# A change to a kernel

A Trainium2 kernel in raw Bass for eight cores. Each change is traced through the code before it is run; then its result is given, and at the end why.

## The inputs

From the reference program:

~~~python
kernel_name = 'mk_macaron_d2_jaxref_r8_9ea596'
~~~

The reference program's inputs, by name, type and shape, before any split over the cores:

~~~text
L0_attn_x: float32 [32, 256, 128]
L0_attn_w_qkv: float32 [384, 128]
L0_attn_w_proj: float32 [128, 128]
L0_attn_b_proj: float32 [128]
L0_ffn_W_r: float32 [128, 128]
L0_ffn_W_k: float32 [128, 128]
L0_ffn_W_v: float32 [128, 128]
L0_ffn_mu_r: float32 [128]
L0_ffn_mu_k: float32 [128]
L1_attn_W_qkv: float32 [128, 3072]
L1_attn_b_qkv: float32 [3072]
L1_attn_W_out: float32 [1024, 128]
L1_attn_b_out: float32 [128]
L1_ffn_weight: float32 [128, 128]
L1_ffn_alpha: float32 [1]
L1_ffn_bias: float32 [128]
~~~

## The kernel

This version passes the check below. Parts that the changes do not touch are left out, as marked.

~~~python
from contextlib import ExitStack
import numpy as np
import concourse.bass as bass
import concourse.mybir as mybir
from concourse.bass_utils import run_bass_kernel_spmd
F32 = mybir.dt.float32
F32R = mybir.dt.float32r
ALU = mybir.AluOpType
ACT = mybir.ActivationFunctionType
AX_X = mybir.AxisListType.X
CORES = 8
BATCH, S, C = 32, 256, 128
NB = BATCH // CORES
P = 128
J = S // P
H, D = 16, 64
HD = H * D
# ... lines 18 to 20 left out
PG = PAIRS // G
VW = 96
ATTN0_SCALE = float(1.0 / np.sqrt(8.0).astype(np.float32))
# ... lines 24 to 38 stand in the diff
    if value > 0:
        eng.wait_ge(sem, value)
class Pair:
# ... lines 42 to 50 left out
def macaron_kernel(nc, x_in, w_qkv0, w_proj0, b_proj0, W_r, W_k, W_v, mu_r, mu_k,
                   W_qkv1, b_qkv1, W_out1, b_out1, w_tern, alpha, bias_tern, pos_t, x_out):
    ctx = ExitStack()
    with ctx:
        def sb(name, shape, dt=F32):
            return ctx.enter_context(nc.sbuf_tensor(name, shape, dt))
        def sem(name):
            return ctx.enter_context(nc.semaphore(name))
        def sems(prefix, names):
            return {n: sem(f"{prefix}_{n}") for n in names.split()}
        x = sb("x", [P, NB, J, C])
        ident, ones = sb("ident", [P, P]), sb("ones", [P, P])
        stats = sb("stats", [P, NB, J, 6])
        moments = sb("moments", [P, NB, J, 2])
        var_eps, rstd = sb("var_eps", [P, NB, J]), sb("rstd", [P, NB, J])
        minus_half = sb("minus_half", [P, J])
        w_raw = sb("w_raw", [P, 8, P])
        FR, FK, FV, WQ, WK, WV, WP, TW = range(8)
        wT = sb("wT", [P, 8, P])
        wr_prev, wk_prev = sb("wr_prev", [P, P]), sb("wk_prev", [P, P])
        w_A = sb("w_A", [P, P])
        mu_rows = sb("mu_rows", [2, P])
        mu = sb("mu", [P, 4])
        bqkv_rows = sb("bqkv_rows", [3 * PAIRS, P])
# ... lines 75 to 81 stand in the diff
        work = sb("work", [P, NB, WORK])
# ... lines 83 to 90 stand in the diff
        wout = sb("wout", [P, PAIRS, C])
        bqkv = sb("bqkv", [P, 3, PAIRS])
        bqk = bqkv[:, 0:2]
# ... lines 94 to 104 left out
        outputs = sb("outputs", [P, 4 * HD])
# ... lines 106 to 108 left out
        banks = [ctx.enter_context(nc.psum_tensor(f"bank{i}", [P, 512], F32)) for i in range(8)]
        def halves(b, w=C):
            return banks[b][:, 0:J * w].rearrange("p (j c) -> p j c", j=J)
        def two(ap):
            return ap.rearrange("p (j c) -> p j c", j=J)
# ... lines 114 to 122 left out
        x_flat = x[:, :, :, :].rearrange("p b j c -> p b (j c)")
        N_CONSTS = 4
        MU_BANK, FR_BANK, FKV_BANK, ATTN0_BANK, TERN_BANK, BQKV_BANK = 2, 6, 3, 3, 3, 3
# ... lines 126 to 165 left out
        def setup_pe(pe):
# ... lines 167 to 171 left out
            for i, k in enumerate((FK, FV)):
                mm = pe.transpose(banks[FKV_BANK][:, i * P:(i + 1) * P], w_raw[:, k, :], ident[:, :])
# ... lines 174 to 176 left out
        def zeros_act(act):
            act.wait_ge(u["consts_ready"], N_CONSTS)
            act.activation(q_rest[:, 1].rearrange("p i (h c) -> p (i h) c", c=P),
                           ones[:, :].unsqueeze(1).to_broadcast([P, PAIRS * J, P]), ACT.Copy,
                           scale=0.0).then_inc(u["attn1_zeroed"], 1)
        def setup_dve(dve):
# ... lines 183 to 187 left out
            for out, share in ((wT[:, FR, :], mu[:, 0:1]), (wr_prev[:, :], mu[:, 2:3])):
                dve.tensor_scalar(out, banks[FR_BANK][:, 0:P], share, None, ALU.mult).then_inc(u["ffn_w_ready"], 1)
        def setup_act(act):
            act.wait_ge(u["mu_ready"], 3)
            act.wait_ge(u["ffn_wT_ready"], 2)
            for out, share in ((wT[:, FK, :], mu[:, 1:2]), (wk_prev[:, :], mu[:, 3:4])):
                act.activation(out, banks[FKV_BANK][:, 0:P], ACT.Copy, scale=share).then_inc(u["ffn_w_ready"], 1)
            act.activation(wT[:, FV, :], banks[FKV_BANK][:, P:2 * P], ACT.Copy, scale=0.25).then_inc(u["ffn_w_ready"], 1)
        N_FFN_W = 5
        def attn0_w_pe(pe):
            pe.wait_ge(u["attn0_w_loaded"], 16 * 2)
            pe.wait_ge(u["ffn_w_ready"], N_FFN_W)
            pe.matmul(banks[ATTN0_BANK][:, 0:P], w_raw[:, WQ, :], w_raw[:, WK, :], start=True, stop=True)
# ... lines 201 to 210 stand in the diff
        def attn0_w_act(act):
            at = banks[ATTN0_BANK]
            act.wait_ge(u["attn0_wT_ready"], 1)
            act.activation(w_A[:, :], at[:, 0:P], ACT.Copy, scale=ATTN0_SCALE).then_inc(u["attn0_w_ready"], 1)
            act.copy(wT[:, WV:WP + 1, :].rearrange("p k c -> p (k c)"), at[:, P:3 * P]).then_inc(u["attn0_w_ready"], 1)
        def tern_abs_dve(dve):
            dve.wait_ge(u["tern_w_loaded"], 16 * 2)
            dve.tensor_reduce(tern[:, 0:1], w_raw[:, TW, :], AX_X, ALU.add,
                              apply_absolute_value=True).then_inc(u["tern_abs"], 1)
        def tern_w_dve(dve):
            at = banks[TERN_BANK]
            count = [0]
            def chained(ins):
                count[0] += 1
# ... lines 225 to 238 stand in the diff
        PIECE = 512
        PIECES = 3 * HD // PIECE
# ... lines 241 to 246 left out
        def w1_hi_act(i):
            def run(act):
                cols, (hi, _) = w1_piece(i)
                act.wait_ge(u["attn1_w_loaded"], 16)
                act.copy(hi, w1_raw[:, cols]).then_inc(u["w1_hi"], 1)
            return run
        def w1_lo(i):
            def run(eng):
                cols, (hi, lo) = w1_piece(i)
                eng.wait_ge(u["w1_hi"], i + 1)
                eng.tensor_tensor(lo, w1_raw[:, cols], hi.bitcast(F32), ALU.subtract).then_inc(u["w1_lo"], 1)
            return run
        def v_ones_pool(pool):
            pool.memset(v1[:, :, :, D:VW], 1.0).then_inc(u["v_ones"], 1)
        def bqkv_pe(pe):
            pe.wait_ge(u["tern_w_ready"], 1)
            pe.wait_ge(u["attn1_b_loaded"], 16 * 4)
            pe.transpose(banks[BQKV_BANK][:, 0:3 * PAIRS], bqkv_rows[:, :],
                         ident[0:3 * PAIRS, 0:3 * PAIRS]).then_inc(u["bqkv_T_ready"], 1)
        def bqkv_act(act):
            act.wait_ge(u["bqkv_T_ready"], 1)
            act.copy(bqkv[:, :, :].rearrange("p z i -> p (z i)"),
                     banks[BQKV_BANK][:, 0:3 * PAIRS]).then_inc(u["bqk_ready"], 1)
        def bv_rows_pe(pe):
            pe.wait_ge(u["bqk_ready"], 1)
            for i in range(PAIRS):
                mm = pe.matmul(banks[BQKV_BANK][:, P:2 * P], bqkv[:, 2, i:i + 1].to_broadcast([P, P]), wout[:, i, :],
                               start=(i == 0), stop=(i == PAIRS - 1))
            mm.then_inc(u["bv_rows_ready"], 1)
        def bout_dve(dve):
            dve.wait_ge(u["bias_loaded"], 16 * 3)
            dve.wait_ge(u["bv_rows_ready"], 1)
# ... lines 279 to 287 stand in the diff
        def ln_moments(dve, q, s):
            for j in range(J):
                dve.wait_ge(q["stats"], J * s + j + 1)
                dve.bn_aggr(moments[:, s, j, :], stats[:, s, j, :]).then_inc(q["moments"], 1)
        def ln_deviation(pool, q, s):
            pool.wait_ge(q["moments"], J * (s + 1))
            pool.tensor_scalar(var_eps[:, s, :], moments[:, s, :, 1], EPS, None, ALU.add).then_inc(q["var_ready"], 1)
            pool.wait_ge(q["var_ready"], s + 1)
            pool.tensor_tensor(rstd[:, s, :], var_eps[:, s, :], minus_half[:, :], ALU.pow).then_inc(q["rstd"], 1)
        def ln_normalise(dve, q, s):
            dve.wait_ge(q["rstd"], s + 1)
            for j in range(J):
# ... lines 300 to 306 stand in the diff
            for j in range(J):
                pe.wait_ge(q["xn_ready"], J * s + j + 1)
                mm = pe.transpose(out[:, j, :], xn[:, s, j, :], ident[:, :])
            mm.then_inc(q["t_ready"], 1)
        CHAIN_BANKS = ([(0, 1)] * 5, [(4, 6)] * 5, [(7, 7)] * 5, [(5, 5)] * AWAY + [(7, 7)] * (5 - AWAY))
        def bank_a(s, at):
            return banks[CHAIN_BANKS[s][at][0]][:, 0:S]
        def bank_b(s, at):
            return banks[CHAIN_BANKS[s][at][1]][:, S:2 * S]
        def shared(s, at):
            return CHAIN_BANKS[s][at][0] == CHAIN_BANKS[s][at][1]
        def enter_banks(pe, s, at):
            if s == 3 and at == AWAY:
# ... lines 320 to 331 stand in the diff
                    turn_tokens(eng, q, s, two(bank_a(s, at)))
                elif step == "keys":
# ... lines 334 to 337 left out
                    eng.matmul(bank_a(s, at), wk_prev[:, :], xT[:, s, 0:S], start=False, stop=True).then_inc(q["k_ready"], 1)
                elif step == "gates":
                    if shared(s, at):
                        eng.wait_ge(q["relu_ready"], s + 1)
                    for j in range(J):
                        eng.matmul(two(bank_b(s, at))[:, j, :], xT[:, s, 1 + j::J], wT[:, FR, :], start=True, stop=False)
                        mm = eng.matmul(two(bank_b(s, at))[:, j, :], xT[:, s, j:S:J], wr_prev[:, :], start=False, stop=True)
                    mm.then_inc(q["r_ready"], 1)
                elif step == "values":
                    eng.wait_ge(q["kact_ready"], s + 1)
                    for j in range(J):
                        mm = eng.matmul(two(bank_a(s, at))[:, j, :], kact[:, s, j::J], wT[:, FV, :], start=True, stop=True)
# ... lines 350 to 365 left out
            def dve(eng, step, s):
# ... lines 367 to 380 left out
                elif step == "branch":
                    eng.wait_ge(q["gate_ready"], s + 1)
                    eng.wait_ge(q["kv_ready"], s + 1)
                    eng.scalar_tensor_tensor(out=branch[:, s, :], in0=gate[:, s, :], scalar=1.0, in1=bank_a(s, at),
                                             op0=ALU.add, op1=ALU.mult).then_inc(q["branch_ready"], 1)
                elif step == "update":
                    update(eng, s)
            def update(eng, s):
                eng.wait_ge(q["branch_ready"], s + 1)
                eng.tensor_tensor(x_flat[:, s, :], x_flat[:, s, :], branch[:, s, :],
                                  ALU.add).then_inc(q["updated"], 1)
            def pool(eng, step, s):
# ... lines 393 to 396 left out
                else:
                    update(eng, s)
# ... lines 399 to 408 stand in the diff
                    enter_banks(eng, s, at)
                    turn_tokens(eng, q, s, two(bank_a(s, at)))
                elif step == "queries":
# ... lines 412 to 414 left out
                    eng.matmul(bank_b(s, at), w_A[:, :], xT[:, s, 1:1 + S], start=True, stop=True).then_inc(q["xA_ready"], 1)
                elif step == "values":
                    for c in range(J):
                        mm = eng.matmul(two(bank_a(s, at))[:, c, :], xT[:, s, 1 + c * P:1 + (c + 1) * P], wT[:, WV, :],
                                        start=True, stop=True)
                    mm.then_inc(q["v_ready"], 1)
                elif step == "scores":
                    eng.wait_ge(q["xA_copied"], s + 1)
                    if shared(s, at):
                        eng.wait_ge(q["v_copied"], s + 1)
                    for j in range(J):
# ... lines 426 to 451 stand in the diff
                if step == "turned":
                    eng.wait_ge(q["t_ready"], s + 1)
                    eng.copy(in_order(xT[:, s, 1:1 + S]), two(bank_a(s, at))).then_inc(q["xT_ready"], 1)
                elif step == "queries":
                    eng.wait_ge(q["xA_ready"], s + 1)
                    if shared(s, at):
                        eng.wait_ge(q["v_ready"], s + 1)
                    eng.copy(xA[:, s, :], bank_b(s, at)).then_inc(q["xA_copied"], 1)
# ... lines 460 to 480 stand in the diff
                    ln_stats(eng, q, s)
                elif step == "moments":
                    ln_moments(eng, q, s)
                elif step == "normalise":
                    ln_normalise(eng, q, s)
                elif step == "maxima":
# ... lines 487 to 495 stand in the diff
                    eng.tensor_tensor(x_flat[:, s, :], x_flat[:, s, :], bank_b(s, at), ALU.add).then_inc(q["updated"], 1)
            def pool(eng, step, s):
                if step == "deviation":
                    ln_deviation(eng, q, s)
                elif step == "normalise":
                    ln_normalise(eng, q, s)
# ... lines 502 to 515 stand in the diff
                    eng.wait_ge(q["xT_ready"], s + 1)
                    for j in range(J):
                        mm = eng.matmul(two(bank_b(s, at))[:, j, :], xT[:, s, 1 + j * P:1 + (j + 1) * P], wT[:, TW, :],
                                        start=True, stop=True)
                    mm.then_inc(q["y_ready"], 1)
            def act(eng, step, s):
                eng.wait_ge(q["t_ready"], s + 1)
                eng.copy(xT[:, s, 1:1 + S], bank_a(s, at)).then_inc(q["xT_ready"], 1)
            def dve(eng, step, s):
                if step == "stats":
                    eng.wait_ge(before["updated"], s + 1)
# ... lines 527 to 550 stand in the diff
            def act(eng, step, s):
                eng.wait_ge(q["t_ready"], s + 1)
# ... lines 553 to 559 stand in the diff
                elif step == "normalise":
                    ln_normalise(eng, q, s)
# ... lines 562 to 565 left out
            def pool(eng, step, s):
                if step == "deviation":
                    ln_deviation(eng, q, s)
                elif step == "normalise":
                    ln_normalise(eng, q, s)
                elif step == "bias":
                    if s == 0:
                        eng.wait_ge(u["bout_ready"], 1)
                    add_bias(eng, q, s, bout_b)
            return dict(plan=[PLAN] * NB, pe=pe, act=act, dve=dve, pool=pool)
# ... lines 576 to 582 stand in the diff
        layer_sems = (f_a, a_b, f_c, t_d, s_e)
        layers = (ffn_layer(0, f_a, None), attn0_layer(1, a_b, f_a), ffn_layer(2, f_c, a_b), tern_layer(3, t_d, f_c),
# ... lines 585 to 591 left out
        Q_BANK, K_BANK, MAX_BANK, MISC, S_BANK, O_BANK = 0, 1, 2, 3, (4, 5), 6
        LAST_BANK = (Q_BANK, K_BANK)
# ... lines 594 to 621 left out
        def last_normed(t):
            if PAIRS - 1 in (last_output(t, 0) or ()):
                return NB - 1
            use = misc_use(t, 0)
            return use[2] if use and use[:2] == ("output", OUT_LAST) else None
        STAGE = {"keys": 0, "queries": 0, "sums": 0, "split keys": 0, "split queries": 0, "rest of keys": 0,
                 "rest of queries": 1, "place again": 1, "maxima 0": 3, "maxima 1": 3, "turn maxima": 3,
# ... lines 629 to 640 stand in the diff
            if name in ("misc 0", "misc 1"):
                use, last = misc_use(t, int(name[-1])), last_output(t, int(name[-1]))
# ... lines 643 to 650 left out
            if name == "deviation":
                return last_normed(t) is not None
            if name in ("bias", "store"):
# ... lines 654 to 659 stand in the diff
            use = misc_use(t, int(name[-1]))
            if engine == "pe":
                if use is None:
                    return PART_US["pe", "outputs"] * len(last_output(t, int(name[-1])))
                return MISC_US[use[0]] * (2 if use[:2] == ("output", OUT_LAST) else 1)
# ... lines 665 to 678 stand in the diff
        def misc_ready(engine, t, place):
            use, last = misc_use(t, place), last_output(t, place)
# ... lines 681 to 688 left out
            if engine == "dve" and what == "tern project":
                return max(misc_done("pe", use), done("pool", "bias", t.n - 1))
            if engine != "pe":
# ... lines 692 to 698 stand in the diff
                return max(free_at, misc_done("act", ("turn", TG - 1, b)))
            if what == "tern turn":
                return max(free_at, done("dve", "normalise", (b + 2) * PAIRS + NORMALISE_AT))
            return max(free_at, misc_done("act", ("tern turn", 0, b)))
        def part_ready(engine, name, t):
# ... lines 704 to 711 left out
                return done("dve", "misc 0", n)
            if name == "bias":
# ... lines 714 to 724 stand in the diff
            if name == "split keys":
                return max(done("dve", "sums", n), done("pe", "scores 1", n - PAIRS))
# ... lines 727 to 730 left out
            if name == "rest of queries":
                return done("act", "split queries", n)
# ... lines 733 to 739 stand in the diff
            if engine == "dve" and name[:6] == "maxima":
                return max(done("pe", name, n), done("pe", "turn maxima", n - 2))
# ... lines 742 to 753 stand in the diff
                           done("pe", "weigh odd" if name[-1] == "1" else "weigh even", n - 2))
            if name == "weigh even":
# ... lines 756 to 760 left out
        ATTN0_W, TERN_W, SPLITS, BIASES, ZEROS = range(NB, NB + 5)
# ... lines 762 to 768 left out
                 ("sp", "place again"), ("sp", "place maxima"), ("sp", "store")]
        LOOP = NB + 5
# ... lines 771 to 794 stand in the diff
        ready = [*STARTS, *LOADED] + [0.0] * len(PARTS)
        ended, part_end, misc_end, pe_us = {}, {}, {}, []
        def passed(s, layer, step):
            return (layer, step) not in {planned[::2][:2] for planned in chain_plan[s][place[s]:]}
        def could_begin(s):
            layer, engine, step = chain_plan[s][place[s]][:3]
            if s >= LOOP:
# ... lines 802 to 813 stand in the diff
                       act=("misc 0", "exp 0", "exp 1", "turned maxima", "split queries", "misc 1", "split keys"),
                       dve=("rest of queries", "maxima 0", "maxima 1", "norm", "misc 0", "normalise", "sums", "misc 1"),
                       pool=("rest of keys", "deviation", "bias"), sp=("place again", "place maxima", "store"))
        def order(s):
            layer, engine, step = chain_plan[s][place[s]][:3]
# ... lines 819 to 821 left out
        while any(place[s] < len(chain_plan[s]) for s in range(CHAINS)):
            begins = {s: could_begin(s) for s in range(CHAINS) if place[s] < len(chain_plan[s])}
            soonest = min(begins, key=begins.get)
            engine = chain_plan[soonest][place[soonest]][1]
            s = min((s for s in begins if chain_plan[s][place[s]][1] == engine
                     and begins[s] <= begins[soonest] + (LEAD[s] if s < LOOP else SLACK)), key=order)
            begin = begins[s]
# ... lines 829 to 833 left out
            if s >= LOOP:
                part_end[engine, step, layer] = begin + us
                if step[:4] == "misc":
                    use = misc_use(Pair(layer), int(step[-1])) or (
# ... lines 838 to 845 left out
        at, seen = 0.0, False
        for k, (begin, s, layer, step) in enumerate(chain_steps["pe"]):
# ... lines 848 to 903 left out
                    eng.wait_ge(layer_sems[AWAY - 1]["updated"], NB)
# ... lines 905 to 1101 left out
                    eng.tensor_tensor(x[:, b], x[:, b], halves(MISC), ALU.add).then_inc(q["updated"], 1)
# ... lines 1103 to 1108 left out
                    eng.tensor_tensor(x[:, b], x[:, b], halves(MISC), ALU.add).then_inc(t_f["updated"], 1)
# ... lines 1110 to 1146 left out
        def attn1_pool(eng):
            def part(name, t):
# ... lines 1149 to 1155 left out
                elif name == "deviation":
                    b = last_normed(t)
                    ln_deviation(eng, t_f, b)
# ... lines 1159 to 1164 stand in the diff
        def attn1_sync(eng):
            def part(name, t):
                if name == "place again":
# ... lines 1168 to 1211 left out
INPUTS = ['L0_attn_x', 'L0_attn_w_qkv', 'L0_attn_w_proj', 'L0_attn_b_proj', 'L0_ffn_W_r', 'L0_ffn_W_k', 'L0_ffn_W_v',
# ... lines 1213 to 1229 left out
    shared = {f"in_{name}": np.ascontiguousarray(inputs[name]) for name in INPUTS[1:]}
# ... lines 1231 to 1235 left out
~~~

## The check

Each version is built for the chip and then run in the instruction-level simulator with its race detector on. The run must end, and the outputs must be finite and agree with the reference within bounds. A version can fail by a data race, a semaphore race, a deadlock, NaN or inf, wrong values, a read of memory that it has not written, or a refusal by the build. The simulator fills memory that was never written with NaN and refuses most reads of bytes that still belong to an earlier tile. The race detector takes semaphore waits and drains, with what follows from them, as order. Queue order serves between TensorE's matmuls and transposes, except in the row-tile case below; on another engine it does not order a compute instruction's write after an earlier compute instruction's read, whatever the distance. It also counts as data races, when nothing orders them, two engines on one PSUM bank and 32-partition quadrant, reads included; two matmuls from different row tiles of one tiling mode into one bank and quadrant; and two Pool instructions in which different Q7 cores both read or both write the same 16 partitions, the cores being counted from each operand's start partition. A wait on an engine's compute instruction covers its earlier compute instructions. Most reads of SBUF or PSUM bytes last written under another tensor's name are refused, padding included.

## Change 1, to the kernel above

~~~diff
--- before.py
+++ after.py
@@ -24,15 +24,15 @@
 ATTN1_SCALE = float(1.0 / np.sqrt(D))
 EPS = 1e-5
 WARM_UP, KEEP_WARM = 16, 25
-STARTS = (0.77, 4.65, 6.38, 8.64)
-FIRST_WEIGHTS, LOADED = 4.3, (8.0, 9.0, 22.0, 18.5, 8.0)
-HOP, CHAIN, PLACED = 0.467, 0.404, 0.503
-LEAD, SLACK = (1.61, 0.25, 0.0, 0.18, 2.33, 0.92, 1.67, 0.02, 0.11), 0.257
-RANK = (-1, -1, 3, 1, 6, 8, -1, 24, -1)
+STARTS = (2.6, 7.0, 7.3, 7.6)
+FIRST_WEIGHTS, LOADED = 6.5, (8.0, 9.0, 22.0, 18.5, 8.0)
+HOPS_IN = (0.29, 0.13, 0.13, 0.13, 2.0)
+LEAD, SLACK = (0.5, 0.25) + (0.0,) * 7, 0.4
+RANK = (-1, -1, -1, -1) + (-1,) * 5
 NEVER = 1e6
-DVE_PIECES = (0, 1, 2, 3)
+DVE_PIECES = (0, 1, 4, 5)
 NORM, UPDATE = "dve", "dve"
-WARM_GAP, WARM_SHARE = 0.109, 0.409
+WARM_GAP, WARM_SHARE = 0.3, 0.6
 AWAY = 2
 SIDE = True
 def wait(eng, sem, value):
@@ -75,7 +75,7 @@
         bproj_b, bout_b, btern_b = sb("bproj_b", [P, C]), sb("bout_b", [P, C]), sb("btern_b", [P, C])
         alpha_b = sb("alpha_b", [P, 1])
         tern = sb("tern", [P, 4])
-        tern_neg = sb("tern_neg", [P, P])
+        tern_neg, tern_w = sb("tern_neg", [P, P]), sb("tern_w", [P, P])
         xn = sb("xn", [P, NB, J, C])
         xT = sb("xT", [P, NB, 1 + S])
         WORK = 8 * S
@@ -83,8 +83,8 @@
         def tile(at, count):
             return work[:, :, at * S:(at + count) * S]
         relu, gate, kact, branch = (tile(i, 1) for i in range(4))
-        xA, v0, orow = tile(0, 1), tile(2, 1), tile(3, 1)
-        prob, probT = tile(4, 2), tile(6, 2)
+        xA, v0, shares = tile(0, 1), tile(2, 1), tile(3, 1)
+        prob, mixed = tile(4, 2), tile(6, 2)
         nmax0, den0, rden0 = (sb(n, [P, NB, J]) for n in ("nmax0", "den0", "rden0"))
         wqk_hi, wqk_lo = sb("wqk_hi", [P, 2, HD], F32R), sb("wqk_lo", [P, 2, HD], F32R)
         wv_hi, wv_lo = sb("wv_hi", [P, HD], F32R), sb("wv_lo", [P, HD], F32R)
@@ -201,10 +201,8 @@
             for i, k in enumerate((WV, WP)):
                 mm = pe.transpose(banks[ATTN0_BANK][:, (i + 1) * P:(i + 2) * P], w_raw[:, k, :], ident[:, :])
             mm.then_inc(u["attn0_wT_ready"], 1)
-        def tern_w_pe(pe):
+        def tern_sum_pe(pe):
             pe.wait_ge(u["attn0_w_ready"], 2)
-            pe.wait_ge(u["tern_w_loaded"], 16 * 2)
-            pe.transpose(banks[TERN_BANK][:, 0:P], w_raw[:, TW, :], ident[:, :]).then_inc(u["tern_wT_ready"], 1)
             pe.wait_ge(u["tern_abs"], 1)
             pe.matmul(banks[TERN_BANK][:, P:P + 1], ones[:, :], tern[:, 0:1], start=True, stop=True
                       ).then_inc(u["tern_sum"], 1)
@@ -225,14 +223,20 @@
                 ins.then_inc(u["tern_chain"], 1)
                 dve.wait_ge(u["tern_chain"], count[0])
             dve.wait_ge(u["tern_sum"], 1)
-            dve.wait_ge(u["tern_wT_ready"], 1)
             chained(dve.tensor_scalar(tern[:, 1:2], at[:, P:P + 1], 1.0 / (C * C), 0.7, ALU.mult, ALU.mult))
             chained(dve.tensor_scalar(tern[:, 2:3], tern[:, 1:2], -1.0, None, ALU.mult))
-            chained(dve.tensor_scalar(tern_neg[:, :], at[:, 0:P], tern[:, 2:3], None, ALU.is_lt))
-            chained(dve.scalar_tensor_tensor(out=wT[:, TW, :], in0=at[:, 0:P], scalar=tern[:, 1:2],
+            chained(dve.tensor_scalar(tern_neg[:, :], w_raw[:, TW, :], tern[:, 2:3], None, ALU.is_lt))
+            chained(dve.scalar_tensor_tensor(out=tern_w[:, :], in0=w_raw[:, TW, :], scalar=tern[:, 1:2],
                                              in1=tern_neg[:, :], op0=ALU.is_gt, op1=ALU.subtract))
-            dve.tensor_scalar(wT[:, TW, :], wT[:, TW, :], alpha_b[:, 0:1], 0.5, ALU.mult,
-                              ALU.mult).then_inc(u["tern_w_ready"], 1)
+            chained(dve.tensor_reduce(tern[:, 3:4], tern_w[:, :], AX_X, ALU.add))
+            chained(dve.tensor_scalar(tern[:, 2:3], tern[:, 3:4], -1.0 / C, None, ALU.mult))
+            chained(dve.tensor_scalar(tern_w[:, :], tern_w[:, :], tern[:, 2:3], alpha_b[:, 0:1], ALU.add, ALU.mult))
+        def tern_turn_pe(pe):
+            pe.wait_ge(u["tern_chain"], 7)
+            pe.transpose(banks[TERN_BANK][:, 0:P], tern_w[:, :], ident[:, :]).then_inc(u["tern_wT_ready"], 1)
+        def tern_turned_act(act):
+            act.wait_ge(u["tern_wT_ready"], 1)
+            act.activation(wT[:, TW, :], banks[TERN_BANK][:, 0:P], ACT.Copy, scale=0.5).then_inc(u["tern_w_ready"], 1)
         def late_setup_pool(pool):
             pool.wait_ge(u["bias_loaded"], 16 * 3)
             pool.tensor_scalar(btern_b[:, :], btern_b[:, :], 0.5, None, ALU.mult).then_inc(u["btern_ready"], 1)
@@ -279,9 +283,9 @@
             dve.tensor_tensor(bout_b[:, :], bout_b[:, :], banks[BQKV_BANK][:, P:2 * P],
                               ALU.add).then_inc(u["bout_ready"], 1)
         LN = "stats moments var_ready rstd xn_ready t_ready"
-        LN_PLAN = (("dve", "stats", 0.4), ("dve", "moments", 0.15), ("pool", "deviation", 0.96),
-                   (NORM, "normalise", 1.15 if NORM == "pool" else 0.6), ("pe", "turn", 0.22))
-        BIAS_PLAN = (("pool", "bias", 0.7, SIDE),)
+        LN_PLAN = (("dve", "stats", 0.57), ("dve", "moments", 0.34), ("pool", "deviation", 1.05),
+                   (NORM, "normalise", 1.6 if NORM == "pool" else 0.72), ("pe", "turn", 0.22))
+        BIAS_PLAN = (("pool", "bias", 0.74, SIDE),)
         def ln_stats(dve, q, s):
             for j in range(J):
                 dve.bn_stats(stats[:, s, j, :], x[:, s, j, :]).then_inc(q["stats"], 1)
@@ -300,7 +304,6 @@
                 dve.tensor_scalar(xn[:, s, j, :], x[:, s, j, :], moments[:, s, j, 0:1], rstd[:, s, j:j + 1],
                                   ALU.subtract, ALU.mult).then_inc(q["xn_ready"], 1)
         def add_bias(pool, q, s, row):
-            pool.wait_ge(q["xn_ready"], J * (s + 1))
             pool.tensor_tensor(x[:, s], x[:, s], row[:, :].unsqueeze(1).to_broadcast([P, J, C]),
                                ALU.add).then_inc(q["bias_added"], 1)
         def turn_tokens(pe, q, s, out):
@@ -320,12 +323,12 @@
                 pe.wait_ge(s_e["x_lo_ready"], 3)
         def ffn_layer(at, q, before):
             first = before is None
-            APART = LN_PLAN + (("act", "turned", 0.27), ("pe", "keys", 0.85), ("pe", "gates", 0.85, SIDE),
-                               ("act", "relu", 0.27), ("act", "square", 0.31), ("act", "gate", 0.27, SIDE),
-                               ("pe", "values", 0.43), ("dve", "branch", 0.34), (UPDATE, "update", 0.34 if UPDATE == "dve" else 0.75))
-            SHARED = LN_PLAN + (("act", "turned", 0.27), ("pe", "keys", 0.85), ("act", "relu", 0.27),
-                                ("act", "square", 0.31), ("pe", "gates", 0.85), ("pe", "values", 0.43),
-                                ("act", "gate", 0.27), ("dve", "branch", 0.34), (UPDATE, "update", 0.34 if UPDATE == "dve" else 0.75))
+            APART = LN_PLAN + (("act", "turned", 0.38), ("pe", "keys", 0.86), ("pe", "gates", 0.9, SIDE),
+                               ("act", "relu", 0.38), ("act", "square", 0.38), ("act", "gate", 0.38, SIDE),
+                               ("pe", "values", 0.45), ("dve", "branch", 0.5), (UPDATE, "update", 0.42 if UPDATE == "dve" else 0.75))
+            SHARED = LN_PLAN + (("act", "turned", 0.38), ("pe", "keys", 0.86), ("act", "relu", 0.38),
+                                ("act", "square", 0.38), ("pe", "gates", 0.9), ("pe", "values", 0.45),
+                                ("act", "gate", 0.38), ("dve", "branch", 0.5), (UPDATE, "update", 0.42 if UPDATE == "dve" else 0.75))
             def pe(eng, step, s):
                 if step == "turn":
                     enter_banks(eng, s, at)
@@ -399,10 +402,10 @@
             return dict(plan=[SHARED if shared(s, at) else APART for s in range(NB)], pe=pe, act=act, dve=dve, pool=pool)
         def attn0_layer(at, q, before):
             PLAN = LN_PLAN + BIAS_PLAN + (
-                ("act", "turned", 0.27), ("pe", "queries", 0.43), ("pe", "values", 0.43, SIDE), ("act", "queries", 0.27),
-                ("act", "values", 0.27, SIDE), ("pe", "scores", 0.85), ("dve", "maxima", 0.6), ("act", "exp", 0.9),
-                ("pe", "turn probs", 0.43), ("act", "turned probs", 0.48), ("dve", "denominators", 0.1, SIDE),
-                ("pe", "weigh", 0.85), ("act", "divide", 0.32), ("pe", "project", 0.43), ("dve", "update", 0.34))
+                ("act", "turned", 0.38), ("pe", "queries", 0.43), ("pe", "values", 0.45, SIDE), ("act", "queries", 0.38),
+                ("act", "values", 0.38, SIDE), ("pe", "scores", 0.85), ("dve", "maxima", 0.69), ("act", "exp 0", 0.68),
+                ("dve", "share 0", 0.52, SIDE), ("act", "exp 1", 0.68), ("dve", "share 1", 0.52), ("pe", "mix", 0.9),
+                ("act", "mixed", 0.59), ("pe", "weigh", 0.86), ("dve", "update", 0.42))
             def pe(eng, step, s):
                 A, B = CHAIN_BANKS[s][at]
                 if step == "turn":
@@ -426,26 +429,22 @@
                         mm = eng.matmul(halves(B, S)[:, j, :], xA[:, s, j * P:(j + 1) * P], xT[:, s, 1:1 + S],
                                         start=True, stop=True)
                     mm.then_inc(q["s_ready"], 1)
-                elif step == "turn probs":
+                elif step == "mix":
                     eng.wait_ge(q["v_copied"], s + 1)
+                    if shared(s, at):
+                        eng.wait_ge(q["exp_ready"], J * (s + 1))
                     for j in range(J):
-                        eng.wait_ge(q["exp_ready"], J * (s + 1) if shared(s, at) else J * s + j + 1)
+                        eng.wait_ge(q["share_ready"], J * s + j + 1)
                         for c in range(J):
-                            mm = eng.transpose(halves(A, S)[:, c, j * P:(j + 1) * P],
-                                               prob[:, s, j * S + c * P:j * S + (c + 1) * P], ident[:, :])
-                    mm.then_inc(q["pT_ready"], 1)
+                            mm = eng.matmul(halves(A, S)[:, c, j * P:(j + 1) * P],
+                                            prob[:, s, j * S + c * P:j * S + (c + 1) * P],
+                                            shares[:, s, j * C:(j + 1) * C], start=True, stop=True)
+                    mm.then_inc(q["mix_ready"], 1)
                 elif step == "weigh":
-                    eng.wait_ge(q["pT_copied"], s + 1)
-                    for j in range(J):
-                        for c in range(J):
-                            mm = eng.matmul(two(bank_b(s, at))[:, j, :], probT[:, s, c * S + j * P:c * S + (j + 1) * P],
-                                            v0[:, s, c * P:(c + 1) * P], start=(c == 0), stop=(c == J - 1))
-                    mm.then_inc(q["o_ready"], 1)
-                elif step == "project":
-                    eng.wait_ge(q["o_copied"], J * (s + 1))
-                    for j in range(J):
-                        mm = eng.matmul(two(bank_b(s, at))[:, j, :], orow[:, s, j * C:(j + 1) * C], wT[:, WP, :],
-                                        start=True, stop=True)
+                    eng.wait_ge(q["mixed"], s + 1)
+                    for c in range(J):
+                        mm = eng.matmul(bank_b(s, at), v0[:, s, c * P:(c + 1) * P], mixed[:, s, c * S:(c + 1) * S],
+                                        start=(c == 0), stop=(c == J - 1))
                     mm.then_inc(q["y_ready"], 1)
             def act(eng, step, s):
                 A, B = CHAIN_BANKS[s][at]
@@ -460,21 +459,14 @@
                 elif step == "values":
                     eng.wait_ge(q["v_ready"], s + 1)
                     eng.copy(v0[:, s, :], bank_a(s, at)).then_inc(q["v_copied"], 1)
-                elif step == "exp":
+                elif step in ("exp 0", "exp 1"):
+                    j = int(step[-1])
                     eng.wait_ge(q["max_ready"], s + 1)
-                    for j in range(J):
-                        eng.activation(prob[:, s, j * S:(j + 1) * S], halves(B, S)[:, j, :], ACT.Exp,
-                                       bias=nmax0[:, s, j:j + 1],
-                                       accum_out=den0[:, s, j:j + 1]).then_inc(q["exp_ready"], 1)
-                elif step == "turned probs":
-                    eng.wait_ge(q["pT_ready"], s + 1)
-                    eng.copy(probT[:, s, :], banks[A][:, :]).then_inc(q["pT_copied"], 1)
-                elif step == "divide":
-                    eng.wait_ge(q["den_ready"], s + 1)
-                    eng.wait_ge(q["o_ready"], s + 1)
-                    for j in range(J):
-                        eng.activation(two(orow[:, s, :])[:, j], two(bank_b(s, at))[:, j], ACT.Copy,
-                                       scale=rden0[:, s, j:j + 1]).then_inc(q["o_copied"], 1)
+                    eng.activation(prob[:, s, j * S:(j + 1) * S], halves(B, S)[:, j, :], ACT.Exp,
+                                   bias=nmax0[:, s, j:j + 1], accum_out=den0[:, s, j:j + 1]).then_inc(q["exp_ready"], 1)
+                elif step == "mixed":
+                    eng.wait_ge(q["mix_ready"], s + 1)
+                    eng.copy(mixed[:, s, :], banks[A][:, :]).then_inc(q["mixed"], 1)
             def dve(eng, step, s):
                 if step == "stats":
                     eng.wait_ge(before["updated"], s + 1)
@@ -487,9 +479,13 @@
                     eng.wait_ge(q["s_ready"], s + 1)
                     eng.tensor_reduce(nmax0[:, s, :], halves(CHAIN_BANKS[s][at][1], S), AX_X, ALU.max,
                                       negate=True).then_inc(q["max_ready"], 1)
-                elif step == "denominators":
-                    eng.wait_ge(q["exp_ready"], J * (s + 1))
-                    eng.reciprocal(rden0[:, s, :], den0[:, s, :]).then_inc(q["den_ready"], 1)
+                elif step in ("share 0", "share 1"):
+                    j = int(step[-1])
+                    eng.wait_ge(q["exp_ready"], J * s + j + 1)
+                    eng.reciprocal(rden0[:, s, j:j + 1], den0[:, s, j:j + 1]).then_inc(q["den_ready"], 1)
+                    eng.wait_ge(q["den_ready"], J * s + j + 1)
+                    eng.tensor_scalar(shares[:, s, j * C:(j + 1) * C], wT[:, WP, :], rden0[:, s, j:j + 1], None,
+                                      ALU.mult).then_inc(q["share_ready"], 1)
                 elif step == "update":
                     eng.wait_ge(q["y_ready"], s + 1)
                     eng.wait_ge(q["bias_added"], s + 1)
@@ -502,14 +498,29 @@
                 elif step == "bias":
                     if s == 0:
                         eng.wait_ge(u["bias_loaded"], 16 * 3)
+                    eng.wait_ge(q["xn_ready"], J * (s + 1))
                     add_bias(eng, q, s, bproj_b)
             return dict(plan=[PLAN] * NB, pe=pe, act=act, dve=dve, pool=pool)
+        def turn_x(pe, s, out):
+            for j in range(J):
+                mm = pe.transpose(out[:, j, :], x[:, s, j, :], ident[:, :])
+            return mm
+        def tern_update(dve, q, s, y):
+            dve.wait_ge(q["y_ready"], s + 1)
+            dve.wait_ge(q["rstd"], s + 1)
+            dve.wait_ge(q["bias_added"], s + 1)
+            for j in range(J):
+                dve.scalar_tensor_tensor(out=x[:, s, j, :], in0=y[:, j, :], scalar=rstd[:, s, j:j + 1],
+                                         in1=x[:, s, j, :], op0=ALU.mult, op1=ALU.add).then_inc(q["updated"], 1)
         def tern_layer(at, q, before):
-            PLAN = LN_PLAN + BIAS_PLAN + (("act", "turned", 0.27), ("pe", "project", 0.43), ("dve", "update", 0.34))
+            PLAN = (("pe", "turn", 0.22, SIDE), ("dve", "stats", 0.57), ("act", "turned", 0.38, SIDE),
+                    ("pool", "bias", 0.74, SIDE), ("dve", "moments", 0.34), ("pe", "project", 0.45, SIDE),
+                    ("pool", "deviation", 1.05), ("dve", "update", 0.7))
             def pe(eng, step, s):
                 if step == "turn":
                     enter_banks(eng, s, at)
-                    turn_tokens(eng, q, s, two(bank_a(s, at)))
+                    eng.wait_ge(before["updated"], s + 1)
+                    turn_x(eng, s, two(bank_a(s, at))).then_inc(q["t_ready"], 1)
                 elif step == "project":
                     if s == 0:
                         eng.wait_ge(u["tern_w_ready"], 1)
@@ -527,24 +538,20 @@
                     ln_stats(eng, q, s)
                 elif step == "moments":
                     ln_moments(eng, q, s)
-                elif step == "normalise":
-                    ln_normalise(eng, q, s)
                 elif step == "update":
-                    eng.wait_ge(q["y_ready"], s + 1)
-                    eng.wait_ge(q["bias_added"], s + 1)
-                    eng.tensor_tensor(x_flat[:, s, :], x_flat[:, s, :], bank_b(s, at), ALU.add).then_inc(q["updated"], 1)
+                    tern_update(eng, q, s, two(bank_b(s, at)))
             def pool(eng, step, s):
                 if step == "deviation":
                     ln_deviation(eng, q, s)
-                elif step == "normalise":
-                    ln_normalise(eng, q, s)
                 elif step == "bias":
                     if s == 0:
                         eng.wait_ge(u["btern_ready"], 1)
+                    eng.wait_ge(q["t_ready"], s + 1)
+                    eng.wait_ge(q["stats"], J * (s + 1))
                     add_bias(eng, q, s, btern_b)
             return dict(plan=[PLAN] * NB, pe=pe, act=act, dve=dve, pool=pool)
         def split_layer(at, q, before):
-            PLAN = LN_PLAN + BIAS_PLAN + (("act", "high", 0.27), ("dve", "low", 0.34))
+            PLAN = LN_PLAN + BIAS_PLAN + (("act", "high", 0.38), ("dve", "low", 0.48))
             def pe(eng, step, s):
                 enter_banks(eng, s, at)
                 turn_tokens(eng, q, s, two(bank_a(s, at)))
@@ -553,7 +560,7 @@
                 eng.copy(x_hi[:, s, :], bank_a(s, at)).then_inc(q["x_hi_ready"], 1)
             def dve(eng, step, s):
                 if step == "stats":
-                    eng.wait_ge(before["updated"], s + 1)
+                    eng.wait_ge(before["updated"], J * (s + 1))
                     ln_stats(eng, q, s)
                 elif step == "moments":
                     ln_moments(eng, q, s)
@@ -576,7 +583,7 @@
         FFN = LN + " xT_ready k_ready r_ready relu_ready gate_ready kact_ready kv_ready branch_ready updated"
         f_a, f_c = sems("fa", FFN), sems("fc", FFN)
         a_b = sems("ab", LN + " bias_added xT_ready xA_ready v_ready xA_copied v_copied s_ready "
-                              "max_ready exp_ready pT_ready pT_copied den_ready o_ready o_copied y_ready updated")
+                              "max_ready exp_ready den_ready share_ready mix_ready mixed y_ready updated")
         t_d = sems("td", LN + " bias_added xT_ready y_ready updated")
         s_e = sems("se", LN + " bias_added x_hi_ready x_lo_ready")
         t_f = sems("tf", LN + " bias_added xT_ready y_ready updated")
@@ -629,12 +636,12 @@
                  "turned maxima": 3, "place maxima": 3, "scores 0": 5, "scores 1": 5, "exp 0": 5, "exp 1": 5,
                  "weigh even": 5, "weigh odd": 6, "norm": 6}
         MISC_PARTS = ("misc 0", "misc 1", "normalise", "deviation", "bias", "store")
-        PART_US = {("pe", "maxima"): 0.24, ("pe", "weigh"): 0.9, ("pe", "scores"): 0.48, ("pe", "keys"): 0.36,
-                   ("pe", "queries"): 0.36, ("pe", "turn"): 0.11, ("pe", "outputs"): 0.45,
-                   ("act", "exp"): 0.6, ("act", "turned"): 0.22, ("act", "split"): 0.8, ("act", "misc"): 0.6,
-                   ("dve", "rest"): 0.8, ("dve", "maxima"): 0.69, ("dve", "norm"): 0.6, ("dve", "sums"): 0.42,
-                   ("dve", "normalise"): 0.6, ("dve", "output"): 1.0, ("dve", "tern"): 0.42,
-                   ("pool", "rest"): 1.5, ("pool", "deviation"): 1.0, ("pool", "bias"): 0.75, ("sp", "place"): 1.35,
+        PART_US = {("pe", "maxima"): 0.236, ("pe", "weigh"): 0.9, ("pe", "scores"): 0.475, ("pe", "keys"): 0.354,
+                   ("pe", "queries"): 0.354, ("pe", "turn"): 0.11, ("pe", "outputs"): 0.45,
+                   ("act", "exp"): 0.59, ("act", "turned"): 0.27, ("act", "split"): 0.86, ("act", "misc"): 0.59,
+                   ("dve", "rest"): 0.96, ("dve", "maxima"): 0.69, ("dve", "norm"): 0.7, ("dve", "sums"): 0.48,
+                   ("dve", "normalise"): 0.72, ("dve", "output"): 1.35, ("dve", "tern"): 0.42,
+                   ("pool", "rest"): 1.6, ("pool", "deviation"): 1.05, ("pool", "bias"): 0.75, ("sp", "place"): 0.9,
                    ("sp", "store"): 0.5}
         MISC_US = {"values": 0.71, "turn": 0.44, "output": 0.9, "tern turn": 0.25, "tern project": 0.45}
         def has_part(engine, name, t):
@@ -654,6 +661,7 @@
                 use = misc_use(t, 1)
                 return bool(use) and use[0] == ("tern turn" if name == "bias" else "tern project")
             return t.exists
+        HOPS = dict(zip(("pe", "act", "dve", "pool", "sp"), HOPS_IN))
         def part_us(engine, name, t):
             if name[:4] != "misc":
                 return PART_US[engine, name.split()[0]]
@@ -665,14 +673,14 @@
             if engine == "act":
                 return PART_US["act", "misc"]
             return PART_US["dve", "tern" if use and use[0] == "tern project" else "output"]
-        def done(engine, name, n, us=HOP):
-            return part_end.get((engine, name, n), NEVER) + us if n >= 0 else 0.0
-        def misc_done(engine, use, us=HOP):
-            return misc_end.get((engine, *use), NEVER) + us
+        def done(engine, name, n):
+            return part_end.get((engine, name, n), NEVER) + HOPS[engine] if n >= 0 else 0.0
+        def misc_done(engine, use):
+            return misc_end.get((engine, *use), NEVER) + HOPS[engine]
         def misc_freed(t, place):
             before = misc_before(t, place)
             if before is None:
-                return max(ended.get((0, END), NEVER), ended.get((BIASES, 0), NEVER)) + HOP
+                return max(ended.get((0, END), NEVER), ended.get((BIASES, 0), NEVER)) + HOPS["dve"]
             if before[0] == "output" and before[1] != OUT_LAST:
                 return 0.0
             return misc_done("act" if before[0] in ("values", "turn", "tern turn") else "dve", before)
@@ -692,7 +700,7 @@
                 return misc_done("pe", use)
             free_at = misc_freed(t, place)
             if what == "values":
-                return max(free_at, ended.get((b, END), NEVER) + HOP)
+                return max(free_at, ended.get((b, END), NEVER) + HOPS["dve"])
             if what == "turn":
                 return max(free_at, done("dve", "norm", b * PAIRS + 2 * part + 1))
             if what == "output":
@@ -714,11 +722,11 @@
                 return done("dve", "normalise", b * PAIRS + NORMALISE_AT)
             if name == "store":
                 return done("dve", "misc 1", n)
-            loaded = ended.get((b, END), NEVER) + HOP
+            loaded = ended.get((b, END), NEVER) + HOPS["dve"]
             if name == "keys":
-                return max(loaded, done("dve", "sums", n - 1), ended.get((SPLITS, PIECES - 1), NEVER) + HOP)
+                return max(loaded, done("dve", "sums", n - 1), ended.get((SPLITS, PIECES - 1), NEVER) + HOPS["dve"])
             if name == "queries":
-                return max(loaded, done("dve", "rest of queries", n - 1), ended.get((SPLITS, PIECES - 1), NEVER) + HOP)
+                return max(loaded, done("dve", "rest of queries", n - 1), ended.get((SPLITS, PIECES - 1), NEVER) + HOPS["dve"])
             if name == "sums":
                 return max(done("pe", "keys", n), done("pool", "rest of keys", n - 2), done("act", "split keys", n - 2),
                            ended.get((BIASES, 0), NEVER))
@@ -733,7 +741,7 @@
             if name == "place again":
                 return max(done("act", "split queries", n), done("act", "split keys", n))
             if name == "maxima 0" and engine == "pe":
-                return max(done("pool", "rest of keys", n), done("sp", "place again", n, PLACED),
+                return max(done("pool", "rest of keys", n), done("sp", "place again", n),
                            done("act", "turned maxima", n - 1))
             if name == "maxima 1" and engine == "pe":
                 return done("dve", "maxima 0", n)
@@ -742,12 +750,12 @@
             if name == "turn maxima":
                 return done("dve", "maxima 1", n)
             if name == "turned maxima":
-                return max(done("pe", "turn maxima", n), done("sp", "place maxima", n - 2, PLACED))
+                return max(done("pe", "turn maxima", n), done("sp", "place maxima", n - 2))
             if name == "place maxima":
                 return done("act", "turned maxima", n)
             if name[:6] == "scores":
-                first = [] if n else [ended.get((1, END), NEVER) + HOP, ended.get((3, AWAY - 1), NEVER) + HOP]
-                return max([done("sp", "place maxima", n, PLACED), done("dve", "rest of queries", n),
+                first = [] if n else [ended.get((1, END), NEVER) + HOPS["dve"], ended.get((3, AWAY - 1), NEVER) + HOPS["dve"]]
+                return max([done("sp", "place maxima", n), done("dve", "rest of queries", n),
                             done("act", "exp" + name[6:], n - 1)] + first)
             if name[:3] == "exp":
                 return max(done("pe", "scores" + name[3:], n),
@@ -771,24 +779,25 @@
         CHAINS = LOOP + len(PARTS)
         chain_plan = [[(at, *planned) for at, layer in enumerate(layers) for planned in layer["plan"][s]] for s in range(NB)]
         chain_plan.append([(0, *planned) for planned in (
-            ("pe", attn0_w_pe, 0.45), ("act", attn0_w_act, 0.5))])
+            ("pe", attn0_w_pe, 0.45), ("act", attn0_w_act, 0.66))])
         chain_plan.append([(0, *planned) for planned in (
-            ("dve", tern_abs_dve, 0.2), ("pe", tern_w_pe, 0.25), ("dve", tern_w_dve, 1.7),
+            ("dve", tern_abs_dve, 0.3), ("pe", tern_sum_pe, 0.11), ("dve", tern_w_dve, 2.0),
+            ("pe", tern_turn_pe, 0.11), ("act", tern_turned_act, 0.3),
             ("pool", late_setup_pool, 0.6))])
         chain_plan.append([(i, *planned) for i in range(PIECES) for planned in (
-            ("act", w1_hi_act(i), 0.52),
-            ("dve", w1_lo(i), 0.6, SIDE) if i in DVE_PIECES else ("pool", w1_lo(i), 1.23, SIDE))])
+            ("act", w1_hi_act(i), 0.59),
+            ("dve", w1_lo(i), 0.75, SIDE) if i in DVE_PIECES else ("pool", w1_lo(i), 1.3, SIDE))])
         chain_plan.append([(0, *planned) for planned in (
-            ("pe", bqkv_pe, 0.1), ("act", bqkv_act, 0.1), ("pe", bv_rows_pe, 1.8), ("dve", bout_dve, 0.2),
+            ("pe", bqkv_pe, 0.1), ("act", bqkv_act, 0.2), ("pe", bv_rows_pe, 1.8), ("dve", bout_dve, 0.3),
             ("pool", v_ones_pool, 0.9))])
         chain_plan.append([(par, "pool", zeros_pool(par), 1.8) for par in range(2)])
         for engine, *names in PARTS:
             chain_plan.append([(n, engine, name, part_us(engine, name, Pair(n))) for n in range(LAST_STEP + 1)
                                for name in names if has_part(engine, name, Pair(n))])
         END = len(layers) - 1
-        after = {(0, 1, "queries"): [(ATTN0_W, 0, HOP)], (0, END, "bias"): [(BIASES, 0, HOP)],
-                 (0, 3, "project"): [(TERN_W, 0, HOP)], (0, 3, "bias"): [(TERN_W, 0, HOP)],
-                 (TERN_W, 0, tern_w_pe): [(ATTN0_W, 0, HOP)], (BIASES, 0, bqkv_pe): [(TERN_W, 0, HOP)], (3, AWAY, "turn"): [(2, END, HOP)]}
+        after = {(0, 1, "queries"): [(ATTN0_W, 0)], (0, END, "bias"): [(BIASES, 0)], (0, 3, "project"): [(TERN_W, 0)],
+                 (0, 3, "bias"): [(TERN_W, 0)], (TERN_W, 0, tern_sum_pe): [(ATTN0_W, 0)],
+                 (BIASES, 0, bqkv_pe): [(TERN_W, 0)], (3, AWAY, "turn"): [(2, END)]}
         chain_steps = {name: [] for name in ("pe", "act", "dve", "pool", "sp")}
         free = dict.fromkeys(chain_steps, 0.0)
         place, last = [0] * CHAINS, [None] * CHAINS
@@ -802,12 +811,12 @@
                 return max(free[engine], part_ready(engine, step, Pair(layer)))
             if 0 < s < NB and place[s - 1] < len(chain_plan[s - 1]) and not passed(s - 1, layer, step):
                 return NEVER
-            hop = 0.0 if last[s] is None else CHAIN if last[s] == engine else HOP
+            hop = 0.0 if last[s] is None else HOPS[last[s]]
             begin = max(free[engine], ready[s] + hop)
             if (s, layer, step) == (0, 0, "keys"):
                 begin = max(begin, FIRST_WEIGHTS)
-            for chain, at, us in after.get((s, layer, step), ()):
-                begin = max(begin, ended.get((chain, at), NEVER) + us)
+            for chain, at in after.get((s, layer, step), ()):
+                begin = max(begin, ended.get((chain, at), NEVER) + HOPS["dve"])
             return begin
         IN_STEP = dict(pe=("maxima 0", "weigh odd", "misc 0", "maxima 1", "scores 0", "scores 1", "keys", "queries",
                            "turn maxima", "misc 1", "weigh even"),
@@ -1159,6 +1168,7 @@
                     eng.wait_ge(t_f["rstd"], b + 1)
                 elif name == "bias":
                     b = misc_use(t, 1)[2]
+                    eng.wait_ge(t_f["xn_ready"], J * (b + 1))
                     add_bias(eng, t_f, b, btern_b)
                     eng.wait_ge(t_f["bias_added"], b + 1)
             return part
~~~

### Trace

1. The hunks in order.
- Scheduler constants: `HOP`, `CHAIN`, `PLACED` give way to `HOPS_IN`; `LEAD`, `RANK`, `STARTS`, `DVE_PIECES` change.
- New SBUF `tern_w` [128,128].
- `orow`/`probT` become `shares`/`mixed`, at the same work offsets.
- The ternary weight chain is rebuilt: `tern_sum_pe`, seven chained DVE steps, `tern_turn_pe`, `tern_turned_act`, bank 3.
- The `LN_PLAN` and `BIAS_PLAN` costs change.
- `add_bias` loses its `xn_ready` wait.
- The FFN costs change.
- attn0: `mix` replaces turned probabilities, `share 0/1` scales `wT[:, WP]`, `project` goes.
- The attn0 bias gains an explicit `xn_ready` wait.
- tern layer: raw x is turned, and the update multiplies by `rstd` with J increments of `updated`.
- split: `stats` waits for `J * (s + 1)`.
- Semaphore names, part costs, `after` entries, and an explicit wait in the attn1 bias.

2. Scheduler tables. `LEAD` has 2+7=9 entries, `RANK` 4+5=9, and `LOOP = NB + 5 = 9`. `HOPS` has five engines. Pieces are 3·1024/512 = 6; `DVE_PIECES` (0,1,4,5) leaves 2 and 3 to Pool, so `w1_lo` still totals 6. `w1_lo` waits for `w1_hi >= i + 1`, and only ScalarE increments that. The consumer's wait is on a left-out line.

3. Ternary chain. Is the count 7 right? The chained calls are threshold, negation, `is_lt`, the `scalar_tensor_tensor`, reduce, negated mean, and the final add/mult: seven. Each does `then_inc(u["tern_chain"], 1)` and is waited for, so the in-place reuse of `tern[:, 2:3]` and `tern_w` is ordered. `w_raw[:, TW]` and alpha are covered by `tern_abs_dve` waiting for `16 * 2`. `tern_turn_pe` waits for 7, hence after the DVE read of bank 3 column 128. ScalarE reads bank 3 after `tern_wT_ready`, and `bqkv_pe` waits for `tern_w_ready`, now ScalarE's increment. Bank 3 is never shared. Algebra: the row mean over inputs is removed from W, so x·Wc equals (x−mean)·W, and for attn1's already normalised input the result is unchanged.

4. attn0. Does `share j` order its operands? It waits for `exp_ready >= J*s + j + 1`; s=0: 1 and 2; s=3: 7 and 8. The reciprocal increments `den_ready` and is waited for; the multiply reads `wT[:, WP]` and increments `share_ready`. `wT[:, WP]` was written under `attn0_w_ready`, ahead of `tern_sum_pe`; the direct attn0 wait is on left-out lines, but `queries` is planned after ATTN0_W. `mix` computes prob[:, c]ᵀ·shares, giving [key, (query row group... )]: the contraction runs over the query partition.

5. Step 4's shape needs correction. The matmul gives lhsT.T @ rhs, with lhsT = prob of query block j, key block c, and rhs = diag-scaled WP. The output has key rows in block c and token columns of block j. `weigh` takes v0 block c as lhsT, contracting keys and leaving channel rows with columns from `mixed`. Its meaning depends on the reference attention form: previously `orow` was likewise used as lhsT untransposed before `project`, so the old y[:, j] = Σq orow[q, ch]·WP[q, :], with orow = rden·P·v. Thus y[ch,o] = Σk v[k,ch] Σq P[q,k]·rden[q]·WP[q,o], which is exactly the new product. Values agree.

6. attn0 banks. Chain 0 has A=0, B=1. `mix` writes all of bank 0 after `v_copied`; ScalarE still reads bank 1 for `exp 1`, a different bank. For shared bank 7, `mix` waits for `exp_ready >= J*(s+1)`. `weigh` waits for `mixed`, then writes bank B half b. The update waits for `y_ready` and reads it with one PSUM input. This closes.

7. tern layer. Does Pool's bias overwrite x too early? It waits for `t_ready >= s+1` and `stats >= J*(s+1)`, covering both readers (`turn_x` and `ln_stats`). `tern_update` waits for `y_ready`, `rstd`, `bias_added`, then writes x with one PSUM input and SBUF scalars. It makes 2 increments per s, so split waiting for 2, 4, 6, 8 matches. Plan order is topological: turn, stats, turned, bias, moments, project, deviation, update. The reuse of `stats` in split follows `updated`, which follows `rstd`, which follows `moments`.

8. Callers of `add_bias`. The deleted line is `pool.wait_ge(q["xn_ready"], J * (s + 1))`. attn0 received an explicit copy; attn1's bias received `eng.wait_ge(t_f["xn_ready"], J * (b + 1))`; tern has its two waits. The fourth caller is in `split_layer`, whose `pool` lies between hunks and is unchanged:
`if s == 0: eng.wait_ge(u["bout_ready"], 1)` then `add_bias(eng, q, s, bout_b)`.
No wait on `xn_ready` remains there.

9. Does anything else order that write after the readers? `NORM` is "dve": `ln_normalise` waits for `rstd >= s+1` and reads `x[:, s, j, :]`. Pool itself produced `rstd` in `ln_deviation`, so Pool is free to go straight from deviation to bias. For s=1, in Pool's queue: var_eps, pow (rstd=2), then possibly other chains' work, then `x[:, 1] += bout_b`. DVE reads `x[:, 1, 0]` and `x[:, 1, 1]` after rstd 2. A Pool wait for a later DVE instruction could happen to cover the reads, for instance another chain's `moments`; for s=0 `bout_ready` may cover them if `bout_dve` stands later on DVE's queue. For every chain to be covered would need such luck four times. Placing bias after normalise and turn in the plan is only a time estimate and emits no semaphore. The engines run independently per the Trainium skill's architecture page, so reader and writer of the same SBUF bytes are unordered.

10. Weighing. The ternary chain, attn0's new product and the tern layer close. The split layer's bias add lost its `xn_ready` wait, its direct ordering against the normalise reads of x. The race detector should report that read/write pair on x; altered values would only follow from it. The remaining uncertainty is accidental cover from another Pool wait. The forecast is a data race on `x` between DVE's `ln_normalise` and Pool's `add_bias` in `split_layer`.

Verdict before the run: it fails with a data race (chance of passing: 8 in 100).

### Result

The version failed with a data race.

~~~text
RaceCondition: Single-core race (core 0)
READ(x) without proper synchronization with prior op WRITE(x) which is Pool instruction #55, but this READ is only synchronized with Pool instructions through #54.
Prior Instruction I-470 :  PL TensorTensor out=[dt.float32@x_set+256:[[1024, 128], [1, 256]]] in=[dt.float32@x_set+256:[[1024, 128], [1, 256]], dt.float32@bout_b_set:[[128, 128], [0, 2], [1, 128]]] op=AluOpType.add  update:S[se_bias_added]++1
Current Instruction I-3774 : DVE TensorScalarPtr out=[dt.float32@xn_set+256:[[1024, 128], [1, 128]]] in=[dt.float32@x_set+256:[[1024, 128], [1, 128]], dt.float32@moments_set+4:[[16, 128], [1, 1]], dt.float32@rstd_set+2:[[8, 128], [1, 1]]] op0=AluOpType.subtract reverse0=False op1=AluOpType.mult reverse1=False apply_transpose=False is_tensor_scalar_addr=False is_scalar_tensor_tensor=False is_tensor_tensor_scan=False negate_second_output=False  update:S[se_xn_ready]++1
~~~

## Trying a fix

Steps 8 and 9 found this fault. `x_set+256` is `x[:, 1]`: I-470, Pool #55, adds `bout_b` (`se_bias_added`), and I-3774 is the DVE normalise for s=1, j=0 (`se_xn_ready`), ordered only behind Pool #54. The fourth `add_bias` caller needs the `xn_ready` wait; printed others have theirs.

~~~diff
--- before.py
+++ after.py
@@ -579,4 +579,5 @@
                     if s == 0:
                         eng.wait_ge(u["bout_ready"], 1)
+                    eng.wait_ge(q["xn_ready"], J * (s + 1))
                     add_bias(eng, q, s, bout_b)
             return dict(plan=[PLAN] * NB, pe=pe, act=act, dve=dve, pool=pool)
~~~

The wait holds the split bias until both normalise reads of each chain are complete, which orders the reported pair. The count is the one the deleted line used, and DVE's normalise depends on `rstd`, not on this bias. The plan places normalise before bias, so a deadlock is unlikely. The remaining risk is a second fault that the race hid, in the new ternary path or in left-out `attn1` lines. Chance of passing: 88 in 100.

The patched version passed the check.

The run confirms that the added wait removes the reported race and that the check finds no second fault behind it; the patched version was not run on a chip. The patch cures the fault. It gives the split bias back the wait that the deleted line made for it, and leaves the rest of the change as it is. The cause's "printed others have theirs" is false of an `xn_ready` wait in `tern_layer`: its bias waits for `t_ready` and `stats`. The printed code shows no other place to mend.

## Why change 1 failed

The deciding rule is the detector's: semaphore waits make order between DVE's read and Pool's later write, and the order of the plan makes none. The Trainium skill's overview agrees that engines run in parallel and synchronise only through semaphores. Before the change, the wait inside `add_bias` held the write back until both normalise instructions of the same s had finished. A chip could be harmed too: if the bias add lands first, x is normalised after the bias with moments taken before it, which gives wrong values.

The trace in hindsight. The forecast was right. Step 8 decided it by counting the callers of `add_bias`, and step 9 followed the order through `rstd`. The message settles step 9's doubt about accidental cover from other Pool waits: s=1, j=0 is uncovered.

Step 3 is false in "Bank 3 is never shared": `FKV_BANK`, `ATTN0_BANK`, `TERN_BANK`, `BQKV_BANK` and `MISC` are all 3. What holds there for the ternary chain is ordering by `tern_chain`, `tern_wT_ready` and `tern_w_ready`. Step 5 is false in "token columns of block j": j picks the query block, while the columns inside it are the 128 output columns of `wT[:, WP]`. Its final product is right.

The direct attn0 weight wait (step 4) and the consumer of the split weights (step 2) rested on left-out lines.

To carry over. When a wait is moved out of a shared helper into its callers, list every caller, including those in code that the diff does not print, and check that each still orders the helper's in-place write after the other engine's reads. Here a producer semaphore such as `rstd` releases the reader and does not show that it has finished.
